# A change to a kernel

A Trainium2 kernel in raw Bass. Each change is traced through the code before it is run; then its result is given, and at the end why.

## The inputs

From the reference program:

~~~python
kernel_name = 'mk_xattn_ffn_d1_seqx_r4_57d4df'
~~~

The reference program's inputs, by name, type and shape:

~~~text
x: float32 [16, 112, 256]
ctx_1024: float32 [16, 375, 256]
mask_BxS2_ik0: int32 [16, 375]
L0_xattn_Wq: float32 [256, 256]
L0_xattn_bq: float32 [256]
L0_xattn_Wk: float32 [256, 256]
L0_xattn_bk: float32 [256]
L0_xattn_Wv: float32 [256, 256]
L0_xattn_bv: float32 [256]
L0_xattn_Wo: float32 [256, 256]
L0_xattn_bo: float32 [256]
L0_ffn_router_w: float32 [256, 8]
L0_ffn_w1: float32 [8, 256, 512]
L0_ffn_w2: float32 [8, 512, 256]
~~~

## The kernel

This version passes the check below. Parts that the changes do not touch are left out, as marked.

~~~python
from contextlib import ExitStack
import concourse.bass as bass
from concourse import mybir
F32 = mybir.dt.float32
F32R = mybir.dt.float32r
I32 = mybir.dt.int32
ALU = mybir.AluOpType
ACT = mybir.ActivationFunctionType
AX = mybir.AxisListType
P = 128
B, S, D = 16, 112, 256
C = 375
CP = C + 1
H, DK = 16, 16
E, F = 8, 512
KD = D // P
KF = F // P
KT = 3
CT = C // KT
PAIRS = H // 2
# ... lines 21 to 23 left out
GB = 4
NG = B // GB
SG = GB * S
# ... lines 27 to 36 left out
R_MASK, R_MAX, ROWS = 96, 98, 100
A1 = 64
VM = A1 + 2 * DK + 1
VW = VM + 1
OW = 2 * DK + 1
# ... lines 42 to 45 left out
N_FILLS = 10
LOOPS = (B - 6) // 2
class Batch:
    def __init__(self, i, off):
        self.i, self.off = i, off
        self.par, self.turn, self.n = off % 2, i + off // 2, 2 * i + off
    def after(self, k):
        return Batch(self.i, self.off + k)
def xattn_moe_kernel(nc, x_rows, x_tiles, ctx_t, mask, wq_t, wk_t, wv_t, wo_t, bq, bk, bv, bo,
                     router_w, w1, w2, out):
    ctx = ExitStack()
    with ctx:
        def sem(name):
            return ctx.enter_context(nc.semaphore(name))
# ... lines 60 to 74 left out
        rw_raw = sb("router_raw", [P, KD, E])
        rwh = sb("router_hi", [P, KD, E], F32R)
        rwl = sb("router_lo", [P, KD, E], F32R)
        bv_b = sb("bv_b", [P, D])
        bo_b = sb("bo_b", [P, D])
        bq_c = sb("bq_c", [P, KD])
        bk_c = sb("bk_c", [P, KD])
        mask_c = sb("mask_c", [2, 2])
        stats = sb("stats", [P, B, 6])
        moments = sb("moments", [P, B, 2])
        std = sb("std", [P, B])
        rstd = sb("rstd", [P, B])
        pos = sb("gate_pos", [P, NT, E])
        eps_c = sb("eps_c", [P, 1])
        w1_raw = sb("w1_raw", [P, KD, F])
        w2_raw = sb("w2_raw", [P, KF, D])
        wraw = [w1_raw[:, 0:2, 0:256], w1_raw[:, 0:2, 256:512], w2_raw[:, 0:2, :], w2_raw[:, 2:4, :]]
# ... lines 92 to 111 left out
        ks = [sb(f"k_stack{p}", [P, PAIRS, CP], F32R) for p in range(2)]
        qs = [sb(f"q_stack{p}", [P, PAIRS, 2 * S], F32R) for p in range(2)]
        vf = sb("v_f32", [CT, KT, D])
        vs = [sb(f"v_stack{p}", [CT, KT, PAIRS, VW], F32R) for p in range(2)]
        q_hl_at = cursor["at"]
        pf = [sb(f"probs_f32{p}", [CT, KT, 4 * S]) for p in range(2)]
        ph = [sb(f"probs_hi{p}", [CT, KT, 4 * S], F32R) for p in range(2)]
        pl = [sb(f"probs_lo{p}", [CT, KT, 4 * S], F32R) for p in range(2)]
        ot_at = cursor["at"]
        ot = [sb(f"out_t{n}", [VM, 4 * S]) for n in range(QUADS)]
        neg_max = sb("neg_max", [S, H])
        mx_h = sb("max_hi", [H, S], F32R)
        mx_l = sb("max_lo", [H, S], F32R)
        rsum = sb("rsum", [S, H])
        ah = sb("attn_rows", [S, D])
        al = sb("attn_rows_by_lo", [S, D])
        attn_end = cursor["at"]
        cursor["at"] = q_hl_at
        qh = [sb(f"q_hi{p}", [P, KD, SG], F32R) for p in range(2)]
        ql = [sb(f"q_lo{p}", [P, KD, SG], F32R) for p in range(2)]
        xr = sb("x_rows_sb", [S, B, D])
        assert cursor["at"] <= ot_at
        cursor["at"] = ot_at
        qf = sb("q_f32", [P, KD, SG])
        assert cursor["at"] <= ot_at + 2 * 4 * S * 4
        cursor["at"] = attn_start
        x2 = sb("x2", [P, NT, D])
        assert cursor["at"] <= attn_start + 6 * KD * CP * 4, "x2 lies where the context's parts were"
# ... lines 140 to 144 left out
        xn2 = sb("xn2", [P, NT, D])
# ... lines 146 to 152 left out
        assert cursor["top"] <= nc.sbuf_usable_end, (cursor, nc.sbuf_usable_end)
        ps = ctx.enter_context(nc.psum_tensor("ps", [P, 8, 512], F32))
        k_scratch = [nc.dram_tensor(f"k_scratch{p}", [KD, H // KD, PARTS, DK, CP], F32).ap() for p in range(2)]
        q_scratch = nc.dram_tensor("q_scratch", [KD, H // KD, PARTS, DK, T], F32).ap()
        aw_in = [sem(f"aw_in{n}") for n in range(4)]
        ctx_in = [sem(f"ctx_in{p}") for p in range(2)]
        k_written = [sem(f"k_written{p}") for p in range(2)]
# ... lines 160 to 167 stand in the diff
            "wh_ready", "wl_ready", "rw_ready"))
        ch_ready, cl_ready, keep_ready, mrow_ready = (sem(n) for n in (
            "ch_ready", "cl_ready", "keep_ready", "mrow_ready"))
        kproj_done, kf_ready, kh_ready, kl_ready = (sem(n) for n in (
            "kproj_done", "kf_ready", "kh_ready", "kl_ready"))
        vproj_done, vf_ready, vh_ready, vl_ready = (sem(n) for n in (
            "vproj_done", "vf_ready", "vh_ready", "vl_ready"))
        smax_done, max_read, maxt_done, mx_ready = (sem(n) for n in (
            "smax_done", "max_read", "maxt_done", "mx_ready"))
        st_done, pf_ready, ph_ready, pl_even, pl_odd, pv_done = (sem(n) for n in (
            "st_done", "pf_ready", "ph_ready", "pl_even", "pl_odd", "pv_done"))
        ot_ready, ott_done, rsum_ready, o_read, an_ready, at_done = (sem(n) for n in (
            "ot_ready", "ott_done", "rsum_ready", "o_read", "an_ready", "at_done"))
        th_ready, tl_ready = (sem(n) for n in (
            "th_ready", "tl_ready"))
        stats_ready, mom_ready, std_ready, rstd_ready, xn_ready = (sem(n) for n in (
            "stats_ready", "mom_ready", "std_ready", "rstd_ready", "xn_ready"))
        xt_done, xh_ready, xl_ready = (sem(n) for n in (
            "xt_done", "xh_ready", "xl_ready"))
        qproj_done, qf_ready, qh_ready, ql_ready = (sem(n) for n in (
            "qproj_done", "qf_ready", "qh_ready", "ql_ready"))
        xb_ready, oproj_done, resid_added, chain_step, xn2_ready = (sem(n) for n in (
            "xb_ready", "oproj_done", "resid_added", "chain_step", "xn2_ready"))
        ft_done, fh_ready, fl_ready, route_done = (sem(n) for n in (
            "ft_done", "fh_ready", "fl_ready", "route_done"))
        logits_read, shifted_ready, gate_exp = (sem(n) for n in (
            "logits_read", "shifted_ready", "gate_exp"))
        ew_ready, h_done, hf_ready, hh_ready, hl_ready = (sem(n) for n in (
            "ew_ready", "h_done", "hf_ready", "hh_ready", "hl_ready"))
        y_done, y_added, out_written = (sem(n) for n in (
            "y_done", "y_added", "out_written"))
        v_rows = vf[:, :, :].rearrange("p k (h a d) -> p (k h) a d", a=2, d=DK)
        def v_part(b, part):
            cols = vs[b.par][:, :, :, :].rearrange("p k h n -> p (k h) n")
            return cols[:, :, DK * part:DK * part + A1 + DK].rearrange(
                "p h (a d) -> p h a d", d=DK)[:, :, 0::A1 // DK, :]
        def group(t, g):
# ... lines 205 to 208 left out
        def has(b):
            return not isinstance(b.n, int) or 0 <= b.n < B
        @block.sync
        def _(sp):
            def load_ctx(b):
                if not early(b, 2):
                    sp.wait_ge(ch_ready, b.n - 1)
                    sp.wait_ge(cl_ready, b.n - 1)
                    sp.wait_ge(keep_ready, b.n - 1)
                for k in range(KD):
                    sp.dma_start(c_raw[b.par][:, k, 0:C], ctx_t[k, :, bass.ds(b.n, 1), :]
                                 .rearrange("p a n -> p (a n)")).then_inc(ctx_in[b.par], 16)
                sp.dma_start(m_raw[b.par][:, 0:C], mask[bass.ds(b.n, 1), :].to_broadcast([P, C]))\
                    .then_inc(ctx_in[b.par], 16)
            def write_keys(b):
                sp.wait_ge(kh_ready, b.n + 1)
                sp.wait_ge(kl_ready, b.n + 1)
                for c, src in enumerate((kh, kh, kl)):
                    for t in range(KD):
                        sp.dma_start(k_scratch[b.par][t, :, c, :, :], src[:, t, :].bitcast(F32))\
                            .then_inc(k_written[b.par], 16)
            def stack_half(b, f):
# ... lines 231 to 234 left out
                pairs = slice(f * PAIRS // 2, (f + 1) * PAIRS // 2)
                sp.dma_start(ks[b.par][0:R_MASK, pairs, :].bitcast(F32),
                             k_scratch[b.par][f].rearrange("(q a) c d n -> (a c d) q n", a=2))\
                    .then_inc(stacked[b.par][f], 16)
                for a in range(2):
                    sp.dma_start(qs[b.par][48 * a:48 * a + 48, pairs, S * a:S * a + S].bitcast(F32),
# ... lines 241 to 243 left out
                sp.dma_start(ks[b.par][R_MASK:R_MASK + 2, pairs, :].bitcast(F32),
                             m_row[b.par][:, :].bitcast(F32).rearrange("p (a n) -> p a n", a=1)
                             .to_broadcast([2, PAIRS // 2, CP])).then_inc(stacked[b.par][f], 16)
            def stack_max(b):
                sp.wait_ge(mx_ready, 2 * (b.n + 1))
                for r, src in ((0, mx_h), (1, mx_l)):
                    sp.dma_start(qs[b.par][R_MAX + r:R_MAX + r + 1, :, :].bitcast(F32)
                                 .rearrange("p q (a n) -> p (q a) n", a=2),
                                 src[:, :].bitcast(F32)).then_inc(mx_stacked[b.par], 16)
            def turn(b):
                if has(b.after(4)):
                    load_ctx(b.after(4))
                if has(b.after(2)):
                    write_keys(b.after(2))
                    stack_half(b.after(2), 0)
                if has(b.after(1)):
                    stack_max(b.after(1))
# ... lines 261 to 297 stand in the diff
                for off in (2, 3):
                    turn(Batch(i, off))
            sp.wait_ge(wh_ready, 4)
            sp.wait_ge(wl_ready, 4)
            sp.dma_start(w1_raw[:, :, :], w1[0].rearrange("k p n -> p k n")).then_inc(ew_in, 16)
            sp.dma_start(w2_raw[:, :, :], w2[0].rearrange("k p n -> p k n")).then_inc(ew_in, 16)
            for b in range(2 + 2 * LOOPS, B):
                turn(Batch(0, b))
            def load_expert(e):
                sp.wait_ge(ew_ready, 4 * e)
                sp.dma_start(w1_raw[:, :, :], w1[bass.ds(e, 1), :, :, :].rearrange("a k p n -> p (a k) n"))\
                    .then_inc(ew_in, 16)
                sp.dma_start(w2_raw[:, :, :], w2[bass.ds(e, 1), :, :, :].rearrange("a k p n -> p (a k) n"))\
                    .then_inc(ew_in, 16)
            sp.wait_ge(vproj_done, 2 * B)
            sp.dma_start(x2[:, :, :], x_tiles.rearrange("n p d -> p n d")).then_inc(x2_in, 16)
# ... lines 314 to 321 left out
        def _(pool):
# ... lines 323 to 325 left out
            last.then_inc(zeros_set, 1)
            pool.memset(eps_c[:, :], LN_EPS)
            pool.memset(ident[:, :], 0.0).then_inc(ident_set, 1)
            pool.wait_ge(ident_set, 1)
            pool.affine_select(out=ident[:, :], in_=ident[:, :], compare_op=ALU.not_equal, fill=1.0, base=0,
                               pattern=[[-1, P]], channel_multiplier=1).then_inc(ident_set, 1)
            pool.wait_ge(ident_set, 2)
            def ctx_low(b):
                pool.wait_ge(ch_ready, b.n + 1)
                pool.tensor_tensor(cl[b.par][:, :, :], c_raw[b.par][:, :, :], ch[b.par][:, :, :].bitcast(F32),
                                   ALU.subtract).then_inc(cl_ready, 1)
            def key_low(b):
                pool.wait_ge(kh_ready, b.n + 1)
                if not early(b, 1):
                    before = b.after(-1)
                    pool.wait_ge(k_written[before.par], 96 * (before.turn + 1))
                pool.tensor_tensor(kl[:, :, :], kf[:, :, :], kh[:, :, :].bitcast(F32), ALU.subtract)\
                    .then_inc(kl_ready, 1)
            def value_low(b):
                pool.wait_ge(vh_ready, b.n + 1)
                heads = [v_part(b, part) for part in range(2)]
                pool.tensor_tensor(heads[1], v_rows, heads[0].bitcast(F32), ALU.subtract).then_inc(vl_ready, 1)
            def probs_low(b, j):
                pool.wait_ge(ph_ready, QUADS * b.n + j + 1)
                pool.tensor_tensor(pl[j % 2][:, :, :], pf[j % 2][:, :, :], ph[j % 2][:, :, :].bitcast(F32),
                                   ALU.subtract).then_inc(pl_odd, 1)
# ... lines 352 to 379 stand in the diff
                if has(b.after(2)):
                    key_low(b.after(2))
                if has(b.after(3)):
                    ctx_low(b.after(3))
                if has(b):
                    probs_low(b, 1)
                if has(b.after(-1)):
                    add_parts(b.after(-1))
                if has(b.after(1)):
                    value_low(b.after(1))
            def split_high(e, par):
                pool.wait_ge(ew_in, 32 * (e + 1))
# ... lines 392 to 395 left out
            def split_low(e, par):
                pool.wait_ge(ew_ready, 4 * e + 2)
                pool.tensor_tensor(w1l[par][:, :, :], w1_raw[:, :, :], w1h[par][:, :, :].bitcast(F32),
                                   ALU.subtract).then_inc(ew_ready, 1)
                pool.tensor_tensor(w2l[par][:, :, :], w2_raw[:, :, :], w2h[par][:, :, :].bitcast(F32),
                                   ALU.subtract).then_inc(ew_ready, 1)
            turn(first)
            turn(first.after(1))
            with pool.Fori(0, LOOPS) as i:
                for off in (2, 3):
                    turn(Batch(i, off))
            turn(Batch(0, B - 4))
            turn(Batch(0, B - 3))
            pool.wait_ge(ql_ready, NG)
            pool.wait_ge(qproj_done, 2 * NG)
            split_high(0, 0)
            turn(Batch(0, B - 2))
            split_low(0, 0)
# ... lines 414 to 420 stand in the diff
                                   bo_b[:, :].rearrange("p (a n) -> p a n", a=1).to_broadcast([P, 2, D]),
                                   ALU.add).then_inc(xb_ready, 1)
            pool.wait_ge(tl_ready, B)
            for e in range(1, E):
                split_high(e, e % 2)
                split_low(e, e % 2)
        @block.scalar
        def _(act):
            def attn_weight(n):
                act.wait_ge(aw_in[n], 16)
                act.copy(wh[:, n, :, :], wraw[n]).then_inc(wh_ready, 1)
            def ctx_high(b):
                act.wait_ge(ctx_in[b.par], 48 * (b.turn + 1))
                if early(b, 2):
                    act.wait_ge(zeros_set, 1)
                else:
                    act.wait_ge(vproj_done, 2 * (b.n - 1))
                act.copy(ch[b.par][:, :, :], c_raw[b.par][:, :, :]).then_inc(ch_ready, 1)
            def key_high(b):
                act.wait_ge(kf_ready, 2 * (b.n + 1))
                if not early(b, 1):
                    before = b.after(-1)
                    act.wait_ge(k_written[before.par], 96 * (before.turn + 1))
                act.copy(kh[:, :, :], kf[:, :, :]).then_inc(kh_ready, 1)
            def value_high(b):
                act.wait_ge(vf_ready, 2 * (b.n + 1))
                if not early(b, 2):
                    act.wait_ge(pv_done, QUADS * (b.n - 1))
                act.copy(v_part(b, 0), v_rows).then_inc(vh_ready, 1)
# ... lines 450 to 453 left out
            def exps(b, j):
# ... lines 455 to 458 left out
                src = ps[0:CT, BK_ST:BK_ST + KT, 0:4 * S]
                act.activation(pf[j % 2][:, :, :], src, ACT.Exp).then_inc(pf_ready, 1)
                if again:
                    act.wait_ge(pv_done, QUADS * b.n + j - 1)
                act.activation(ph[j % 2][:, :, :], src, ACT.Exp).then_inc(ph_ready, 1)
            def out_copy(b, j):
                act.wait_ge(pv_done, QUADS * b.n + j + 1)
# ... lines 466 to 482 stand in the diff
                    act.wait_ge(qproj_done, 2 * (g - 1))
                act.copy(xh[g % 2][:, :, :], ps[:, 0:2, 0:SG]).then_inc(xh_ready, 1)
            def q_high(g):
                act.wait_ge(qf_ready, 2 * (g + 1))
# ... lines 487 to 502 stand in the diff
                if has(b):
                    exps(b, 0)
                if has(b.after(-1)):
                    out_copy(b.after(-1), 2)
                if has(b.after(2)):
                    key_high(b.after(2))
# ... lines 509 to 512 left out
                if has(b.after(3)):
                    ctx_high(b.after(3))
# ... lines 515 to 517 left out
                if has(b.after(1)):
                    value_high(b.after(1))
# ... lines 520 to 526 left out
            with act.Fori(0, LOOPS) as i:
                for off in (2, 3):
                    turn(Batch(i, off))
            for b in range(2 + 2 * LOOPS, B + 1):
                turn(Batch(0, b))
            def flat_high(g):
                act.wait_ge(ft_done, g + 1)
                act.copy(group(fh, g), ps[:, BK_T + g % 2, :].rearrange("p (k n) -> p k n", k=KD))\
# ... lines 535 to 555 left out
        def _(dve):
            def attn_weight_low(n):
                dve.wait_ge(wh_ready, n + 1)
                dve.tensor_tensor(wl[:, n, :, :], wraw[n], wh[:, n, :, :].bitcast(F32), ALU.subtract)\
                    .then_inc(wl_ready, 1)
            def masks(b):
                dve.wait_ge(ctx_in[b.par], 48 * (b.turn + 1))
                if early(b, 2):
                    dve.wait_ge(zeros_set, 1)
                else:
                    dve.wait_ge(stacked[b.par][1], 64 * b.turn)
                dve.tensor_scalar(keep[b.par][:, :], m_raw[b.par][:, :], 0.0, None, ALU.not_equal)\
                    .then_inc(keep_ready, 1)
                dve.wait_ge(keep_ready, b.n + 1)
                dve.tensor_scalar(m_row[b.par][:, :], keep[b.par][0:2, :], mask_c[:, 0:1], mask_c[:, 1:2],
                                  ALU.mult, ALU.add).then_inc(mrow_ready, 1)
            def keys(b):
                for t in range(KD):
                    dve.wait_ge(kproj_done, 2 * b.n + t + 1)
                    if t == 0 and not early(b, 1):
                        dve.wait_ge(kl_ready, b.n)
                    dve.scalar_tensor_tensor(out=kf[:, t, :], in0=ps[:, BK_KV + t, 0:CP], scalar=bk_c[:, t:t + 1],
                                             in1=keep[b.par][:, :], op0=ALU.add, op1=ALU.mult)\
                        .then_inc(kf_ready, 1)
            def values(b):
                if not early(b, 1):
                    dve.wait_ge(vl_ready, b.n)
                dve.wait_ge(vproj_done, 2 * b.n + 1)
                dve.tensor_tensor(vf[:, 0:2, :], ps[0:CT, BK_KV, :].rearrange("p (k n) -> p k n", k=2),
                                  bv_b[0:CT, :].rearrange("p (a n) -> p a n", a=1).to_broadcast([CT, 2, D]),
                                  ALU.add).then_inc(vf_ready, 1)
                dve.wait_ge(vproj_done, 2 * b.n + 2)
                dve.tensor_tensor(vf[:, 2, :], ps[0:CT, BK_KV + 1, 0:D], bv_b[0:CT, :], ALU.add)\
                    .then_inc(vf_ready, 1)
            def attn_low(b):
                dve.wait_ge(th_ready, b.n + 1)
                col = bass.ds(S * b.n, S)
                dve.tensor_tensor(tl[:, :, col], ps[:, BK_AT, 0:KD * S].rearrange("p (k n) -> p k n", k=KD),
                                  th[:, :, col].bitcast(F32), ALU.subtract).then_inc(tl_ready, 1)
            def max_rows(b):
                dve.wait_ge(maxt_done, b.n + 1)
                if not early(b, 1):
                    before = b.after(-1)
                    dve.wait_ge(mx_stacked[before.par], 32 * (before.turn + 1))
                dve.tensor_copy(mx_h[:, :], ps[0:H, BK_MAX, 0:S]).then_inc(mx_ready, 1)
                dve.wait_ge(mx_ready, 2 * b.n + 1)
                dve.tensor_tensor(mx_l[:, :], ps[0:H, BK_MAX, 0:S], mx_h[:, :].bitcast(F32), ALU.subtract)\
                    .then_inc(mx_ready, 1)
            def maxima(b, heads):
                for h in heads:
                    dve.wait_ge(smax_done, H * b.n + h + 1)
                    if h == 0 and not early(b, 1):
                        dve.wait_ge(maxt_done, b.n)
                    dve.tensor_reduce(neg_max[:, h:h + 1], ps[0:S, BK_MAX + h % 2, 0:CP], AX.X, ALU.max,
                                      negate=True).then_inc(max_read, 1)
            def probs_low(b, j):
                dve.wait_ge(ph_ready, QUADS * b.n + j + 1)
                dve.tensor_tensor(pl[j % 2][:, :, :], pf[j % 2][:, :, :], ph[j % 2][:, :, :].bitcast(F32),
                                  ALU.subtract).then_inc(pl_even, 1)
            def normalise(b):
                dve.wait_ge(ott_done, b.n + 1)
                o = ps[0:S, BK_KV:BK_KV + 2, 0:8 * OW].rearrange("p k (h d) -> p k h d", h=8)
                r = rsum[:, :].rearrange("p (k h) -> p k h", k=2)
                dve.reciprocal(r, o[:, :, :, 2 * DK]).then_inc(rsum_ready, 1)
# ... lines 620 to 622 left out
                wide = rsum[:, :].rearrange("p (k h a) -> p k h a", k=2, a=1).to_broadcast([S, 2, 8, DK])
                for part, dst in ((0, ah), (1, al)):
                    dve.tensor_tensor(dst[:, :].rearrange("p (h k d) -> p k h d", k=2, h=8),
                                      o[:, :, :, DK * part:DK * (part + 1)], wide, ALU.mult).then_inc(o_read, 1)
            first = Batch(0, 0)
            dve.memset(mask_c[:, 0:1], -NEG_LO)
            dve.memset(mask_c[:, 1:2], NEG_LO).then_inc(const_set, 1)
            dve.wait_ge(const_set, 1)
            dve.memset(mask_c[0:1, 0:1], -NEG_HI)
            for e in range(E):
# ... lines 633 to 656 stand in the diff
            def x_low(g):
                dve.wait_ge(xh_ready, g + 1)
                dve.tensor_tensor(xl[g % 2][:, :, :], ps[:, 0:2, 0:SG], xh[g % 2][:, :, :].bitcast(F32),
                                  ALU.subtract).then_inc(xl_ready, 1)
            def queries(g):
                for t in range(KD):
                    dve.wait_ge(qproj_done, 2 * g + t + 1)
                    if g and t == 0:
# ... lines 665 to 691 stand in the diff
                    maxima(after, range(0, 4))
                    values(after)
                    maxima(after, range(4, 10))
                if has(b):
                    probs_low(b, 0)
                if has(after):
                    maxima(after, range(10, 12))
                if has(b.after(3)):
                    masks(b.after(3))
                if has(before):
                    normalise(before)
                if has(after):
                    maxima(after, range(12, H))
                    max_rows(after)
                if has(b):
                    probs_low(b, 2)
                if has(b.after(3)):
                    keys(b.after(3))
# ... lines 710 to 713 left out
            with dve.Fori(0, LOOPS) as i:
                for off in (2, 3):
                    turn(Batch(i, off))
            for b in range(2 + 2 * LOOPS, B + 1):
                turn(Batch(0, b))
# ... lines 719 to 730 left out
            def row_stats(g):
                dve.wait_ge(resid_added, g + 1)
                for n in (2 * g, 2 * g + 1):
                    last = dve.bn_stats(st2[:, n, :], x2[:, n, :])
# ... lines 735 to 757 left out
            def flat_low(g):
                dve.wait_ge(fh_ready, g + 1)
                dve.tensor_tensor(group(fl, g), ps[:, BK_T + g % 2, :].rearrange("p (k n) -> p k n", k=KD),
                                  group(fh, g).bitcast(F32), ALU.subtract).then_inc(fl_ready, 1)
# ... lines 762 to 795 left out
            def h_low(s, par):
                dve.wait_ge(hh_ready, s + 1)
                dve.tensor_tensor(hl[par][:, :, :], hf[par][:, :, :], hh[par][:, :, :].bitcast(F32),
                                  ALU.subtract).then_inc(hl_ready, 1)
# ... lines 800 to 835 left out
        def _(pe):
            def product(o, terms):
                for n, (lhs, rhs) in enumerate(terms):
                    last = pe.matmul(o, lhs, rhs, start=n == 0, stop=n == len(terms) - 1)
                return last
            def project_keys(b):
                pe.wait_ge(ch_ready, b.n + 1)
                pe.wait_ge(cl_ready, b.n + 1)
                if early(b, 4):
                    if b.n:
                        pe.wait_ge(*{1: (vf_ready, 2), 2: (kf_ready, 4), 3: (vf_ready, 4)}[b.n])
                else:
                    pe.wait_ge(o_read, 2 * (b.n - 3))
                for t in range(KD):
                    m = slice(t * P, (t + 1) * P)
                    product(ps[:, BK_KV + t, 0:CP],
                            [(w[:, 0, k, m], c[b.par][:, k, :]) for k in range(KD)
                             for w, c in ((wh, ch), (wl, ch), (wh, cl))]).then_inc(kproj_done, 1)
            def project_values(b, k3):
                if k3 == 0:
                    if early(b, 1):
                        pe.wait_ge(kf_ready, 2)
                    elif has(b.after(1)):
                        pe.wait_ge(kf_ready, 2 * (b.n + 2))
                    else:
# ... lines 861 to 867 stand in the diff
            def head_scores(b, heads):
                for h in heads:
                    if h % HALF == 0:
                        pe.wait_ge(stacked[b.par][h // HALF], 64 * (b.turn + 1))
                    if h >= 2:
                        pe.wait_ge(max_read, H * b.n + h - 1)
                    elif h == 0 and not early(b, 1):
                        pe.wait_ge(mx_ready, 2 * b.n)
                    elif h == 1 and not early(b, 3):
                        pe.wait_ge(tl_ready, b.n - 2)
                    pe.matmul(ps[0:S, BK_MAX + h % 2, 0:CP],
                              qs[b.par][0:R_MAX, h // 2, S * (h % 2):S * (h % 2) + S],
                              ks[b.par][0:R_MAX, h // 2, :], start=True, stop=True).then_inc(smax_done, 1)
            def max_transpose(b):
                pe.wait_ge(max_read, H * (b.n + 1))
                pe.transpose(ps[0:H, BK_MAX, 0:S], neg_max[:, :], ident[0:S, 0:S]).then_inc(maxt_done, 1)
            def quad_scores(b, j):
# ... lines 885 to 888 left out
                for k3 in range(KT):
                    for q in range(2):
                        last = pe.matmul(ps[0:CT, BK_ST + k3, 2 * S * q:2 * S * (q + 1)],
                                         ks[b.par][0:ROWS, 2 * j + q, k3 * CT:(k3 + 1) * CT],
                                         qs[b.par][0:ROWS, 2 * j + q, :], start=True, stop=True)
                last.then_inc(st_done, 1)
            def quad_outputs(b, j):
                pe.wait_ge((pl_even, pl_odd)[j % 2], 2 * b.n + j // 2 + 1)
                if j == 0:
                    pe.wait_ge(vl_ready, b.n + 1)
                if not (early(b, 1) and j < 1):
                    pe.wait_ge(ot_ready, QUADS * b.n + j)
                for q in range(2):
                    cols = slice(2 * S * q, 2 * S * (q + 1))
                    last = product(ps[0:VM, BK_OUT, cols],
                                   [(vs[b.par][:, k3, 2 * j + q, 0:VM], part[j % 2][:, k3, cols])
                                    for k3 in range(KT) for part in (ph, pl)])
# ... lines 906 to 925 left out
            def turn(b):
# ... lines 927 to 931 left out
                if has(after):
                    head_scores(after, range(0, 2))
                    project_values(after, 0)
                    head_scores(after, range(2, 3))
                    project_values(after, 1)
                    head_scores(after, range(3, 4))
                    project_values(after, 2)
                    head_scores(after, range(4, 5))
# ... lines 940 to 943 left out
                if has(after):
                    head_scores(after, range(5, 10))
                if has(b):
                    quad_scores(b, 2)
                if has(after):
                    head_scores(after, range(10, 12))
# ... lines 950 to 953 left out
                if has(after):
                    head_scores(after, range(12, H))
                if has(b):
                    quad_scores(b, 3)
                if has(after):
                    max_transpose(after)
                if has(b):
                    quad_outputs(b, 1)
                if has(b.after(3)):
                    project_keys(b.after(3))
# ... lines 964 to 975 stand in the diff
                    pe.wait_ge(ident_set, 2)
                else:
                    pe.wait_ge(xl_ready, g)
                for k in range(KD):
                    for b in range(GB):
                        last = pe.transpose(ps[:, k, S * b:S * (b + 1)], xr[:, GB * g + b, k * P:(k + 1) * P],
# ... lines 982 to 1005 stand in the diff
                for off in (2, 3):
                    turn(Batch(i, off))
            for b in range(2 + 2 * LOOPS, B + 1):
                turn(Batch(0, b))
            def project_output(g):
                for a in range(2):
                    m = slice((2 * g + a) * P, (2 * g + a + 1) * P)
                    last = product(ps[:, g, D * a:D * (a + 1)],
# ... lines 1014 to 1025 left out
            def route(g):
                pe.wait_ge(fl_ready, g + 1)
                for n in (2 * g, 2 * g + 1):
                    m = slice(n * P, (n + 1) * P)
# ... lines 1030 to 1034 left out
            def hidden(s, g, par, wpar, e):
# ... lines 1036 to 1039 left out
                m = slice(g * TG, (g + 1) * TG)
                for f in range(KF):
                    c = slice(f * P, (f + 1) * P)
# ... lines 1043 to 1058 left out
            pe.wait_ge(wl_ready, 4)
            pe.wait_ge(th_ready, B)
            pe.wait_ge(tl_ready, B)
# ... lines 1062 to 1114 left out
~~~

## The check

Each version is built for the chip and then run in the instruction-level simulator with its race detector on. The run must end, and the outputs must be finite and agree with the reference within bounds. A version can fail by a data race, a semaphore race, a deadlock, NaN or inf, wrong values, a read of memory that it has not written, or a refusal by the build. The simulator fills memory that was never written with NaN and refuses most reads of bytes that still belong to an earlier tile.

## Change 1, to the kernel above

~~~diff
--- before.py
+++ after.py
@@ -160,8 +160,8 @@
         stacked = [[sem(f"stacked{p}_{f}") for f in range(2)] for p in range(2)]
         mx_stacked = [sem(f"mx_stacked{p}") for p in range(2)]
         q_written = [sem(f"q_written{p}") for p in range(2)]
-        bias_in, xr_in, x2_in, rw_in, ew_in = (sem(n) for n in (
-            "bias_in", "xr_in", "x2_in", "rw_in", "ew_in"))
+        bias_in, vo_bias_in, xr_first_in, xr_rest_in, x2_in, rw_in, ew_in = (sem(n) for n in (
+            "bias_in", "vo_bias_in", "xr_first_in", "xr_rest_in", "x2_in", "rw_in", "ew_in"))
         zeros_set, const_set, ident_set, filled = (sem(n) for n in (
             "zeros_set", "const_set", "ident_set", "filled"))
         wh_ready, wl_ready, rw_ready = (sem(n) for n in (
@@ -261,37 +261,50 @@
                 if has(b.after(2)):
                     stack_half(b.after(2), 1)
             first = Batch(0, 0)
-            sp.dma_start(wraw[0], wk_t.rearrange("k p n -> p k n")).then_inc(aw_in[0], 16)
-            sp.wait_ge(zeros_set, 1)
-            load_ctx(first)
-            sp.dma_start(xr[:, :, :], x_rows.rearrange("b s d -> s b d")).then_inc(xr_in, 16)
-            sp.dma_start(wraw[1], wv_t.rearrange("k p n -> p k n")).then_inc(aw_in[1], 16)
-            sp.dma_start(bk_c[:, :], bk).then_inc(bias_in, 16)
-            sp.dma_start(bv_b[:, :], bv.to_broadcast([P, D])).then_inc(bias_in, 16)
-            sp.dma_start(bq_c[:, :], bq).then_inc(bias_in, 16)
-            load_ctx(first.after(1))
-            sp.dma_start(wraw[2], wq_t.rearrange("k p n -> p k n")).then_inc(aw_in[2], 16)
-            sp.dma_start(wraw[3], wo_t.rearrange("k p n -> p k n")).then_inc(aw_in[3], 16)
-            sp.dma_start(bo_b[:, :], bo.to_broadcast([P, D])).then_inc(bias_in, 16)
-            sp.dma_start(rw_raw[:, :, :], router_w.rearrange("k p n -> p k n")).then_inc(rw_in, 16)
-            write_keys(first)
-            load_ctx(first.after(2))
-            write_keys(first.after(1))
-            load_ctx(first.after(3))
-            for g in range(NG):
+            def load_rows(group, done):
+                sp.dma_start(xr[:, group, :], x_rows[group].rearrange("b s d -> s b d")).then_inc(done, 16)
+            def load_weight(n, w):
+                sp.dma_start(wraw[n], w.rearrange("k p n -> p k n")).then_inc(aw_in[n], 16)
+            def write_queries(g):
                 sp.wait_ge(qh_ready, g + 1)
                 sp.wait_ge(ql_ready, g + 1)
                 for c, src in enumerate((qh, ql, qh)):
                     for t in range(KD):
                         sp.dma_start(q_scratch[t, :, c, :, SG * g:SG * g + SG],
                                      src[g % 2][:, t, :].bitcast(F32)).then_inc(q_written[g % 2], 16)
+            second = first.after(1)
+            load_weight(0, wk_t)
+            sp.wait_ge(zeros_set, 1)
+            load_ctx(first)
+            load_rows(slice(0, GB), xr_first_in)
+            sp.dma_start(bk_c[:, :], bk).then_inc(bias_in, 16)
+            sp.dma_start(bq_c[:, :], bq).then_inc(bias_in, 16)
+            load_weight(1, wq_t)
+            load_rows(slice(GB, B), xr_rest_in)
+            load_weight(2, wv_t)
+            sp.dma_start(bv_b[:, :], bv.to_broadcast([P, D])).then_inc(vo_bias_in, 16)
+            load_ctx(second)
+            load_weight(3, wo_t)
+            sp.dma_start(bo_b[:, :], bo.to_broadcast([P, D])).then_inc(vo_bias_in, 16)
+            sp.dma_start(rw_raw[:, :, :], router_w.rearrange("k p n -> p k n")).then_inc(rw_in, 16)
+            write_keys(first)
+            write_queries(0)
+            sp.wait_ge(q_written[0], 96)
+            sp.wait_ge(filled, 3)
+            for f in range(2):
+                stack_half(first, f)
+            load_ctx(first.after(2))
+            write_keys(second)
+            write_queries(1)
+            load_ctx(first.after(3))
             sp.wait_ge(filled, N_FILLS)
+            for f in range(2):
+                stack_half(second, f)
+            write_queries(2)
+            stack_max(first)
+            write_queries(3)
             for p in range(2):
                 sp.wait_ge(q_written[p], 96 * NG // 2)
-            for b in (first, first.after(1)):
-                for f in range(2):
-                    stack_half(b, f)
-            stack_max(first)
             turn(first)
             turn(first.after(1))
             with sp.Fori(0, LOOPS) as i:
@@ -352,28 +365,41 @@
             def add_parts(b):
                 pool.wait_ge(o_read, 2 * (b.n + 1))
                 pool.tensor_tensor(ah[:, :], ah[:, :], al[:, :], ALU.add).then_inc(an_ready, 1)
+            def query_low(g):
+                pool.wait_ge(qh_ready, g + 1)
+                if g >= 2:
+                    pool.wait_ge(q_written[g % 2], 96)
+                pool.tensor_tensor(ql[g % 2][:, :, :], qf[:, :, :], qh[g % 2][:, :, :].bitcast(F32), ALU.subtract)\
+                    .then_inc(ql_ready, 1)
+            fills = [(ks[0][R_MASK:ROWS, :, :], 1.0), (qs[0][0:R_MASK, :, :], 0.0), (qs[0][R_MASK:ROWS, :, :], 1.0),
+                     (vs[0][:, :, :, OW - 1::A1], 1.0), (vs[0][:, :, :, OW:A1], 0.0),
+                     (ks[1][R_MASK:ROWS, :, :], 1.0), (qs[1][0:R_MASK, :, :], 0.0), (qs[1][R_MASK:ROWS, :, :], 1.0),
+                     (vs[1][:, :, :, OW - 1::A1], 1.0), (vs[1][:, :, :, OW:A1], 0.0)]
+            assert len(fills) == N_FILLS
+            def fill(numbers):
+                for n in numbers:
+                    what, value = fills[n]
+                    pool.memset(what.bitcast(F32), value).then_inc(filled, 1)
+                    pool.wait_ge(filled, n + 1)
             first = Batch(0, 0)
+            second = first.after(1)
+            fill(range(0, 2))
             ctx_low(first)
             pool.wait_ge(cl_ready, 1)
-            fills = [(vs[p][:, :, :, OW - 1::A1], 1.0) for p in range(2)]
-            fills += [(vs[p][:, :, :, OW:A1], 0.0) for p in range(2)]
-            fills += [(ks[p][R_MASK:ROWS, :, :], 1.0) for p in range(2)]
-            fills += [(qs[p][0:R_MASK, :, :], 0.0) for p in range(2)]
-            fills += [(qs[p][R_MASK:ROWS, :, :], 1.0) for p in range(2)]
-            assert len(fills) == N_FILLS
-            for n, (what, value) in enumerate(fills):
-                if n == 2:
-                    ctx_low(first.after(1))
-                    pool.wait_ge(cl_ready, 2)
-                if n == 4:
-                    key_low(first)
-                    value_low(first)
-                    pool.wait_ge(kl_ready, 1)
-                    pool.wait_ge(vl_ready, 1)
-                pool.memset(what.bitcast(F32), value).then_inc(filled, 1)
-                pool.wait_ge(filled, n + 1)
-            key_low(first.after(1))
+            fill(range(2, 5))
+            key_low(first)
+            ctx_low(second)
+            query_low(0)
+            pool.wait_ge(ql_ready, 1)
+            fill(range(5, 8))
+            value_low(first)
+            pool.wait_ge(vl_ready, 1)
+            fill(range(8, N_FILLS))
+            key_low(second)
+            query_low(1)
+            query_low(2)
             ctx_low(first.after(2))
+            query_low(3)
             def turn(b):
                 if has(b.after(-1)):
                     probs_low(b.after(-1), 3)
@@ -414,7 +440,7 @@
             turn(Batch(0, B - 1))
             turn(Batch(0, B))
             pool.wait_ge(x2_in, 16)
-            pool.wait_ge(bias_in, 64)
+            pool.wait_ge(vo_bias_in, 32)
             for g in range(NTG):
                 pair = slice(2 * g, 2 * g + 2)
                 pool.tensor_tensor(x2[:, pair, :], x2[:, pair, :],
@@ -466,17 +492,13 @@
                 if j == 0 and not early(b, 1):
                     act.wait_ge(ott_done, b.n)
                 act.copy(ot[j][:, :], ps[0:VM, BK_OUT, 0:4 * S]).then_inc(ot_ready, 1)
-            attn_weight(0)
-            first = Batch(0, 0)
-            ctx_high(first)
-            attn_weight(1)
-            ctx_high(first.after(1))
-            attn_weight(2)
-            act.wait_ge(mom_ready, B)
-            act.wait_ge(ident_set, 1)
-            act.activation(std[0:S, :], moments[0:S, :, 1], ACT.Sqrt, bias=eps_c[0:S, :]).then_inc(std_ready, 1)
-            key_high(first)
-            value_high(first)
+            def x_std(g):
+                act.wait_ge(mom_ready, GB * (g + 1))
+                if g == 0:
+                    act.wait_ge(ident_set, 1)
+                cols = slice(GB * g, GB * (g + 1))
+                act.activation(std[0:S, cols], moments[0:S, cols, 1], ACT.Sqrt, bias=eps_c[0:S, :])\
+                    .then_inc(std_ready, 1)
             def x_high(g):
                 act.wait_ge(xt_done, g + 1)
                 if g >= 2:
@@ -487,16 +509,32 @@
                 if g >= 2:
                     act.wait_ge(q_written[g % 2], 96)
                 act.copy(qh[g % 2][:, :, :], qf[:, :, :]).then_inc(qh_ready, 1)
+            first = Batch(0, 0)
+            second = first.after(1)
+            attn_weight(0)
+            ctx_high(first)
+            x_std(0)
+            attn_weight(1)
             x_high(0)
-            key_high(first.after(1))
-            for g in range(NG):
-                if g + 1 < NG:
-                    x_high(g + 1)
-                q_high(g)
+            key_high(first)
+            x_std(1)
+            ctx_high(second)
+            attn_weight(2)
+            q_high(0)
+            x_high(1)
+            x_std(2)
+            value_high(first)
+            key_high(second)
+            q_high(1)
+            x_high(2)
+            x_std(3)
+            q_high(2)
+            x_high(3)
+            ctx_high(first.after(2))
+            q_high(3)
             attn_weight(3)
             act.wait_ge(rw_in, 16)
             act.copy(rwh[:, :, :], rw_raw[:, :, :]).then_inc(rw_ready, 1)
-            ctx_high(first.after(2))
             for p in range(2):
                 act.wait_ge(q_written[p], 96 * NG // 2)
             def turn(b):
@@ -633,24 +671,18 @@
                 dve.memset(pos[:, :, e:e + 1], float(E - e))
             dve.memset(mask_c[0:1, 1:2], NEG_HI).then_inc(const_set, 1)
             dve.wait_ge(const_set, 2)
-            attn_weight_low(0)
-            masks(first)
-            attn_weight_low(1)
-            dve.wait_ge(bias_in, 64)
-            dve.wait_ge(xr_in, 16)
-            for b in range(B):
-                dve.bn_stats(stats[0:S, b, :], xr[:, b, :]).then_inc(stats_ready, 1)
-            for b in range(B):
-                dve.wait_ge(stats_ready, b + 1)
-                dve.bn_aggr(moments[0:S, b, :], stats[0:S, b, :]).then_inc(mom_ready, 1)
-            keys(first)
-            values(first)
-            masks(first.after(1))
-            attn_weight_low(2)
-            dve.wait_ge(std_ready, 1)
-            dve.reciprocal(rstd[0:S, :], std[0:S, :]).then_inc(rstd_ready, 1)
-            dve.wait_ge(rstd_ready, 1)
+            def x_stats(g):
+                dve.wait_ge(xr_rest_in if g else xr_first_in, 16)
+                for b in range(GB * g, GB * (g + 1)):
+                    dve.bn_stats(stats[0:S, b, :], xr[:, b, :]).then_inc(stats_ready, 1)
+                for b in range(GB * g, GB * (g + 1)):
+                    dve.wait_ge(stats_ready, b + 1)
+                    dve.bn_aggr(moments[0:S, b, :], stats[0:S, b, :]).then_inc(mom_ready, 1)
             def normalise_x(g):
+                dve.wait_ge(std_ready, g + 1)
+                cols = slice(GB * g, GB * (g + 1))
+                dve.reciprocal(rstd[0:S, cols], std[0:S, cols]).then_inc(rstd_ready, 1)
+                dve.wait_ge(rstd_ready, g + 1)
                 for b in range(GB * g, GB * (g + 1)):
                     dve.tensor_scalar(xr[:, b, :], xr[:, b, :], moments[0:S, b, 0:1], rstd[0:S, b:b + 1],
                                       ALU.subtract, ALU.mult).then_inc(xn_ready, 1)
@@ -665,27 +697,42 @@
                         dve.wait_ge(ql_ready, g)
                     dve.tensor_scalar(qf[:, t, :], ps[:, (2, BK_OUT)[t], 0:SG], bq_c[:, t:t + 1], DK ** -0.5,
                                       ALU.add, ALU.mult).then_inc(qf_ready, 1)
-                dve.wait_ge(qh_ready, g + 1)
-                dve.tensor_tensor(ql[g % 2][:, :, :], qf[:, :, :], qh[g % 2][:, :, :].bitcast(F32), ALU.subtract)\
-                    .then_inc(ql_ready, 1)
+            second, third = first.after(1), first.after(2)
+            attn_weight_low(0)
+            x_stats(0)
+            masks(first)
             normalise_x(0)
+            dve.wait_ge(bias_in, 32)
+            keys(first)
+            attn_weight_low(1)
             x_low(0)
-            keys(first.after(1))
+            x_stats(1)
             normalise_x(1)
-            for g in range(NG):
-                if g + 1 < NG:
-                    x_low(g + 1)
-                if g + 2 < NG:
-                    normalise_x(g + 2)
-                queries(g)
+            queries(0)
+            attn_weight_low(2)
+            x_low(1)
+            dve.wait_ge(vo_bias_in, 32)
+            values(first)
+            x_stats(2)
+            normalise_x(2)
+            masks(second)
+            keys(second)
+            queries(1)
+            x_low(2)
+            maxima(first, range(0, 8))
+            x_stats(3)
+            normalise_x(3)
+            queries(2)
+            x_low(3)
+            maxima(first, range(8, H))
+            max_rows(first)
+            queries(3)
+            masks(third)
+            keys(third)
             attn_weight_low(3)
             dve.wait_ge(rw_ready, 1)
             dve.tensor_tensor(rwl[:, :, :], rw_raw[:, :, :], rwh[:, :, :].bitcast(F32), ALU.subtract)\
                 .then_inc(rw_ready, 1)
-            masks(first.after(2))
-            keys(first.after(2))
-            maxima(first, range(H))
-            max_rows(first)
             def turn(b):
                 after, before = b.after(1), b.after(-1)
                 if has(after):
@@ -861,7 +908,7 @@
                         pe.wait_ge(o_read, 2 * (b.n - 2))
                 m = slice(k3 * CT, (k3 + 1) * CT)
                 last = product(ps[0:CT, BK_KV + k3 // 2, D * (k3 % 2):D * (k3 % 2) + D],
-                               [(c[b.par][:, k, m], w[:, 1, k, :]) for k in range(KD)
+                               [(c[b.par][:, k, m], w[:, 2, k, :]) for k in range(KD)
                                 for w, c in ((wh, ch), (wh, cl), (wl, ch))])
                 if k3 != 0:
                     last.then_inc(vproj_done, 1)
@@ -964,12 +1011,6 @@
                 if has(before):
                     attn_transpose(before)
             first = Batch(0, 0)
-            pe.wait_ge(wl_ready, 1)
-            project_keys(first)
-            pe.wait_ge(wl_ready, 2)
-            for k3 in range(KT):
-                project_values(first, k3)
-            project_keys(first.after(1))
             def x_transpose(g):
                 pe.wait_ge(xn_ready, GB * (g + 1))
                 if g == 0:
@@ -982,24 +1023,35 @@
                                             ident[0:S, 0:S])
                 last.then_inc(xt_done, 1)
             def project_queries(g):
-                pe.wait_ge(wl_ready, 3)
+                pe.wait_ge(wl_ready, 2)
                 pe.wait_ge(xl_ready, g + 1)
                 for t in range(KD):
                     if g >= 1:
                         pe.wait_ge(qf_ready, 2 * g - 1 + t)
                     m = slice(t * P, (t + 1) * P)
                     product(ps[:, (2, BK_OUT)[t], 0:SG],
-                            [(w[:, 2, k, m], x[g % 2][:, k, :]) for k in range(KD)
+                            [(w[:, 1, k, m], x[g % 2][:, k, :]) for k in range(KD)
                              for w, x in ((wh, xh), (wl, xh), (wh, xl))]).then_inc(qproj_done, 1)
+            pe.wait_ge(wl_ready, 1)
+            project_keys(first)
             x_transpose(0)
-            for g in range(NG):
-                if g + 1 < NG:
-                    x_transpose(g + 1)
-                project_queries(g)
+            project_queries(0)
+            x_transpose(1)
+            pe.wait_ge(wl_ready, 3)
+            for k3 in range(KT):
+                project_values(first, k3)
+            project_keys(first.after(1))
+            project_queries(1)
+            x_transpose(2)
+            pe.wait_ge(filled, 3)
+            head_scores(first, range(0, 8))
+            project_queries(2)
+            x_transpose(3)
+            head_scores(first, range(8, H))
+            max_transpose(first)
+            project_queries(3)
             project_keys(first.after(2))
             pe.wait_ge(filled, N_FILLS)
-            head_scores(first, range(H))
-            max_transpose(first)
             turn(first)
             turn(first.after(1))
             with pe.Fori(0, LOOPS) as i:
~~~

### Trace

1. The diff, in order.
 - Semaphores: `bias_in` loses two loads to `vo_bias_in`, and `xr_in` becomes `xr_first_in` and `xr_rest_in`.
 - SP: weights load as wk, wq, wv, wo. `write_queries(g)` is interleaved with the key writes, `stack_half(first)` comes after `filled` 3, and `stack_half(second)` after `filled` 10.
 - Pool: the fills are reordered, and `query_low` takes over the writes of `ql`.
 - Pool tail: waits `vo_bias_in` 32.
 - ACT: `x_std(g)` works on four columns at a time, with a new order.
 - DVE: `x_stats(g)`, a reciprocal per group, and a new order with `maxima(first)` split.
 - PE: the values use weight 2 and the queries weight 1. `head_scores(first)` is issued between the query groups.

2. Weights. `load_weight(1, wq_t)` and `load_weight(2, wv_t)` fill slots 1 and 2. `project_values` reads `w[:, 2, k, :]` behind `wl_ready` 3, and `project_queries` reads `w[:, 1, k, m]` behind `wl_ready` 2. Both `attn_weight` and `attn_weight_low` run 0, 1, 2, 3, so the counts match the slots. Slot 3 is unchanged.

3. Biases. `bk_c` and `bq_c` give `bias_in` 32, awaited before `keys(first)`. `bv_b` and `bo_b` give `vo_bias_in` 32, awaited by DVE before `values(first)` and by Pool before it adds `bo_b`. Each wait equals the full total of its DMAs, as the Trainium skill's DMA page on increments of 16 asks.

4. Statistics. `xr_first_in` covers batches 0-3, and `xr_rest_in` covers 4-15. `mom_ready` reaches 4, 8, 12 and 16, and `x_std(g)` waits 4(g+1). `normalise_x(g)` waits `std_ready` g+1, then `rstd_ready` g+1 after its own reciprocal. The columns of different groups are disjoint. These two semaphores now end at 4 instead of 1. The printed later code does not wait on them; parts of the second norm are left out.

5. Can `qf` be overwritten before Pool reads it? `queries(g)` has `if g and t == 0:` followed by `dve.wait_ge(ql_ready, g)`. `ql_ready` g comes from Pool, which waited `qh_ready` g, so both readers have finished. For `ql[0]`, group 2 waits `q_written[0]` 96, and `qh[0]` on ACT waits the same. The operands of `query_low` are all SBUF, legal for Pool.

6. Could another DMA meet `q_written[0]` 96? `write_queries(0)` issues 3 x 2 DMAs, which is 96. `write_queries(2)` needs `qh_ready` 3 and `ql_ready` 3, which follow the ACT and Pool waits for 96, and SP has passed its own wait earlier in program order. On parity 1, group 3 needs `qh_ready` 4 and `ql_ready` 4, behind the same kind of waits. Every wait has one meaning.

7. Does `stack_half(first)` read or write too early? It writes `ks[0]` and `qs[0]`. Fills 0, 1 and 2 are the `ks[0]` tail rows, `qs[0][0:R_MASK]` and the `qs[0]` tail rows, and SP waits `filled` 3. Batches 0 to 3 lie in query group 0 (GB=4), which `q_written[0]` 96 covers; `stack_half(second)` uses the same group and waits `filled` 10. The waits for the keys inside `stack_half` are in left-out lines; the loop's `turn` calls `stack_half` directly after `write_keys` too, and `mrow_ready` 1 comes before `keys(first)` on DVE.

8. `vs` fills now run beside `value_high(first)`. The parts use columns 0-31 and 64-95. The fills use 32, 96 and 33-63, so nothing overlaps.

9. Aliasing. `qh`, `ql` and `xr` lie over the probability tiles, and `qf` over the first two `ot` tiles. The early `maxima(first)` and `max_rows` write `neg_max`, `mx_h` and `mx_l`, allocated after all the `ot` tiles, outside `qf`. ACT's `exps(first)` still follows the waits for `q_written` 192 on both parities, which imply that all `xr`, `qf`, `qh` and `ql` reads have ended.

10. PSUM. The transposes use banks 0-1, and the queries bank 2 and `BK_OUT`. `head_scores` uses `BK_MAX` and the next one. The constants are left out; the literal 2 fits a three-bank `BK_ST` starting at 0, and in `turn` the max banks already run beside `BK_ST`, `BK_OUT` and `BK_KV`. The transposes wait `xl_ready` g, and the queries wait `qf_ready` 2g-1+t. For `BK_KV`: values(0) wait `kf_ready` 2, keys(1) `vf_ready` 2 and keys(2) `kf_ready` 4, and DVE runs keys 0, values 0, keys 1 in that order.

11. Deadlock, first part. DVE `normalise_x(0)` needs `x_std(0)`, which ACT runs after `ctx_high(first)`. `keys(first)` needs `cl_ready` 1, which Pool gives after fills 0-1. `x_low(0)` needs `x_high(0)`, fed by transpose 0. `normalise_x(1)` needs `x_std(1)`, behind `key_high(first)` with `kf_ready` already 2. `queries(0)` needs `wl_ready` 2 and `xl_ready` 1, both met. `attn_weight_low(2)` needs ACT's `attn_weight(2)` after `ctx_high(second)`, whose load is unconditional. `x_low(1)` needs transpose 1, after `project_queries(0)`: met.

12. Middle part. `values(first)` needs `wl_ready` 3: met. `keys(second)` needs `cl_ready` 2 and `kl_ready` 1; Pool runs `key_low(first)` then `ctx_low(second)`. ACT `key_high(second)` needs `k_written[0]` 96, from `write_keys(first)`. `x_low(2)` then follows transpose 2. `maxima(first, 0..7)` needs `stacked[0][0]` 64; SP gets there with `ql_ready` 1 and `filled` 3, and no later DVE work is required. PE head h waits `max_read` h-1, in step with DVE.

13. Last part. `normalise_x(3)` needs `x_std(3)`, after `x_high(2)`. `queries(2)` needs `ql_ready` 2, from `query_low(1)` after `key_low(second)`. `x_low(3)` needs `x_high(3)`, after `q_high(2)`. Heads 8-15 and `max_rows` precede `queries(3)` on DVE, and on PE the heads and the transpose precede `project_queries(3)`. ACT's `ctx_high(first.after(2))` before `q_high(3)` needs SP's load, issued after the first stacks with `keep_ready` 1. SP `load_ctx(first.after(3))` needs `keep_ready` 2, from `masks(second)`. `stack_max(first)` precedes `write_queries(3)` and needs only `mx_ready` 2. No cycle appears.

14. Context buffers. `ctx_in[0]` gets its second 48 only after `ch_ready` 1 and `keep_ready` 1, so both waits at 48 have passed. `masks(third)` waits `stacked[0][1]` 64 before it rewrites `m_row[0]`, and `keys(third)` follows it, which also holds the next `k_scratch[0]` write behind the stack's read.

15. Weighing: no fault is found. The riskiest new access is the early stack and `head_scores(first)` during the query groups. `filled` 3, `q_written[0]` 96 and `stacked` 64 close it. What remains rests on the hidden bank constants and the hidden lines of `stack_half`. The forecast is a pass.

Verdict before the run: it passes the check (chance of passing: 84 in 100).

### Result

The version failed with a data race.

~~~text
PsumBankConflict: PSUM bank conflict (core 0): PE WRITE(ps) and the earlier DVE READ(ps) both use PSUM bank 2, partitions 0-31, and nothing orders them: the earlier instruction is DVE instruction #106 and engine PE is only synchronized with DVE instructions through #105.
Prior Instruction I-1660 : DVE TensorScalarPtr wait:S[ql_ready]>=3 out=[dt.float32@q_f32_121_set:[[896, 128], [1, 448]]] in=[dt.float32@ps_set+1024:[[4096, 128], [1, 448]], dt.float32@bq_c_59_set:[[2, 128], [1, 1]], 0.25] op0=AluOpType.add reverse0=False op1=AluOpType.mult reverse1=False apply_transpose=False is_tensor_scalar_addr=False is_scalar_tensor_tensor=False is_tensor_tensor_scan=False negate_second_output=False  update:S[qf_ready]++1
Current Instruction I-3064 :  PE Matmult out=[dt.float32@ps_set+1024:[[4096, 125], [1, 224]]] in=[dt.float32r@q_stack0_95_set:[[1792, 100], [1, 224]], dt.float32r@k_stack0_93_set+250:[[3008, 100], [1, 125]]] start_tensor_calc=True stop_tensor_calc=True tile_size=(128, 128) tile_position=(0, 0) 
~~~

## Trying a fix

The current instruction is a PE matmul writing `ps` from column 1024 in the printed AP's units: bank 2, with `qs[0]` and `ks[0]` from column 250, so `quad_scores(first, j)` at k3 = 2. The earlier one, DVE #106, waits `ql_ready` 3 and reads bank 2: `queries(3)`, t = 0.

Before the change, DVE ran `maxima(first)` after all queries, so PE's `max_read` waits covered these reads. The change moved `maxima(first, range(8, H))` and `max_rows(first)` ahead of `queries(3)`. PE's own `project_queries(3)` waits only `qf_ready` 5 and 6, and `project_keys(first.after(2))` waits 4 on `kf_ready`.

PE must wait `qf_ready` 2 * NG before `turn(first)`. That also covers t = 1 in `BK_OUT`, which `quad_outputs` rewrites. Moving the maxima back would undo the interleaving.

~~~diff
--- before.py
+++ after.py
@@ -1052,4 +1052,5 @@
             project_queries(3)
             project_keys(first.after(2))
+            pe.wait_ge(qf_ready, 2 * NG)
             pe.wait_ge(filled, N_FILLS)
             turn(first)
~~~

Four groups with two increments each give `qf_ready` 8, so the wait names the last read of bank 2 and of `BK_OUT`. Banks 0 and 1 are already covered by `xl_ready` 4 in `project_queries(3)`. `queries(3)` needs only products that PE issued before the wait and `ql_ready` 3, so no cycle arises. The remaining risk is a second fault in the turns, where left-out lines may rely on the old order. Chance of passing: 86 in 100.

The patched version passed the check.

The run confirms that with `pe.wait_ge(qf_ready, 2 * NG)` the reported pair is ordered and no second fault shows in the check; the patched version was not run on a chip. The patch cures the fault: the wait's 8 is the full count of `qf_ready`. It gives up any overlap of PE's `turn(first)` with `queries(3)`, including work there that touches neither bank 2 nor `BK_OUT`; the early maxima stay. The "must" of the try is too strict about the place: the wait has to come before PE's first write of bank 2 in the turn, not before the whole turn.

## Why change 1 failed

The deciding rule comes from the message and the Trainium skill's PSUM page: engines must be ordered by bank and quadrant. That page says a PE write meeting a VectorE read raises an error and mostly gives the reader wrong data, so on a chip the run could end with that error and wrong queries if the two overlap. A PE write that came first would also replace the products that `queries(3)` has to read (not run). Besides the old place of the maxima, SP's wait for `q_written` 192 on both parities, ahead of the first stacks, protected these reads.

The trace in hindsight. Step 10 stopped too early. It took `BK_ST` to start at bank 0 and put the queries in bank 2, then checked only handoffs among transposes, queries and projections. It did not ask who writes bank 2 after `project_queries(3)`, although the printed `quad_scores` writes `ps[0:CT, BK_ST + k3, ...]` for three k3.

Step 13 quoted the decisive order, `max_rows` before `queries(3)`, but used it only to exclude a cycle.

Step 9 tested the end of the prologue for ACT, where `q_written` 192 on both parities holds; PE had no such wait, and the patched version gives it one on `qf_ready`. The value of `BK_ST` is in left-out lines, but the literal 2 and step 10's own reading of a three-bank `BK_ST` at 0 gave reason to check this pair before the run; the message confirms the reading. The riskiest access named in step 15, the early `head_scores(first)`, is not the reported one. Step 15 was also wrong to leave open only the hidden bank constants and the hidden lines of `stack_half`: the missing order between DVE's last query reads and PE's first turn was open too.

To carry over. When a prologue is interleaved so that one engine's work moves ahead of its last PSUM accesses, check for each bank and quadrant that the next access from another engine still waits, directly or through other engines, on the increments of those accesses or on something ordered after them. Include the first step of the main loop.
